# A change to a kernel

A Trainium2 kernel in raw Bass. Each change is traced through the code before it is run; then its result is given, and at the end why.

## The inputs

From the reference program:

~~~python
kernel_name = 'mk_adj_resnorm_d4_adj_128_167b89'
~~~

The reference program's inputs, by name, type and shape:

~~~text
x: float32 [64, 256, 128]
adj: float32 [256, 256]
L0_gnn_q: float32 [128, 128]
L0_gnn_k: float32 [128, 128]
L0_gnn_v: float32 [128, 128]
L1_gnn_w3_w: float32 [128, 256]
L1_gnn_w3_b: float32 [128]
L1_gnn_u3_w: float32 [128, 128]
L1_gnn_u3_b: float32 [128]
L1_gnn_w4_w: float32 [128, 256]
L1_gnn_w4_b: float32 [128]
L1_gnn_w5_w: float32 [128, 256]
L1_gnn_w5_b: float32 [128]
L1_gnn_u5_w: float32 [128, 128]
L1_gnn_u5_b: float32 [128]
L2_gnn_weight_1: float32 [128, 128, 7]
L3_gnn_psi_w: float32 [128, 128]
L3_gnn_psi_b: float32 [128]
L3_gnn_phi1_w: float32 [256, 128]
L3_gnn_phi1_b: float32 [128]
L3_gnn_phi2_w: float32 [128, 128]
L3_gnn_phi2_b: float32 [128]
~~~

## The kernel

This version passes the check below. Parts that the changes do not touch are left out, as marked.

~~~python
from contextlib import ExitStack
import concourse.bass as bass
from concourse import mybir
ALU = mybir.AluOpType
ACT = mybir.ActivationFunctionType
F32 = mybir.dt.float32
F32R = mybir.dt.float32r
EPS = 1e-5
def wait_count(eng, sem, count):
    if not isinstance(count, int) or count > 0:
        eng.wait_ge(sem, count)
def weave(first, second, behind):
    at = None
    for s in first:
        if at is None and s >= behind[0]:
            at = next(second)
        while at is not None and at < len(behind) and behind[at] <= s:
            at = next(second)
        yield s
    yield from second
def adj_resnorm_d4_kernel(nc, t, out):
    BATCHES, N, D = t["x"].shape
    assert D == 128 and N == 256
    KC = N // 128
    GB = 2
    TILES = GB * KC
    COLS = GB * N
    GROUPS = BATCHES // GB
    STEPS = 5
    SCORE = 1.0 / (8.0 * float(D) ** 0.5)
    x_view = t["x"].rearrange("b (c p) d -> p (b c) d", p=128)
    out_view = out.rearrange("b (c p) d -> p (b c) d", p=128)
    with ExitStack() as top:
        def keep(name, shape, dt=F32):
            return top.enter_context(nc.sbuf_tensor(name, shape, dt))
        psum = top.enter_context(nc.psum_tensor("psum", [128, 8, 512], F32))
        x1_dram = nc.dram_tensor("x1_dram", [GROUPS, 128, COLS], F32, kind="Internal").ap()
        h_dram = nc.dram_tensor("h_dram", [GROUPS, 128, COLS], F32, kind="Internal").ap()
# ... lines 39 to 71 left out
                def _(sp):
                    both = weave(attention["sync"](sp), gated["sync"](sp), [31])
                    for _ in weave(both, conv["sync"](sp), [150, 150, 159, 162]):
                        pass
                @block.gpsimd
                def _(pool):
                    both = weave(attention["gpsimd"](pool), gated["gpsimd"](pool), [31, 32, 33, 34])
                    for _ in weave(both, conv["gpsimd"](pool), [155, 159, 162]):
                        pass
                @block.tensor
                def _(pe):
                    both = weave(attention["tensor"](pe), gated["tensor"](pe), [31, 32, 33, 34])
                    for _ in weave(both, conv["tensor"](pe), [154, 158, 162]):
                        pass
                @block.scalar
                def _(act):
                    both = weave(attention["scalar"](act), gated["scalar"](act), [31, 32, 33, 34])
                    for _ in weave(both, conv["scalar"](act), [154, 156, 158, 160, 162]):
                        pass
                @block.vector
                def _(dve):
                    both = weave(attention["vector"](dve), gated["vector"](dve), [31.5, 32.5, 33.5, 34.5])
                    for _ in weave(both, conv["vector"](dve), [154, 158, 162]):
                        pass
def combine_stats(dve, stats, moments, parts, var_eps, parts_done, terms_done, var_done, n):
    D = 128
    dve.tensor_tensor(moments[:, :, :], stats[:, :, 0:3], stats[:, :, 3:6], ALU.add)
    dve.tensor_tensor(parts[:, 0, :], stats[:, :, 1], stats[:, :, 4], ALU.subtract).then_inc(parts_done, 1)
    dve.wait_ge(parts_done, n + 1)
    dve.tensor_scalar(parts[:, 1, :], moments[:, :, 2], 1.0 / D, EPS, ALU.mult, ALU.add)
    dve.scalar_tensor_tensor(out=parts[:, 2, :], in0=parts[:, 0, :], scalar=0.25, in1=parts[:, 0, :],
                             op0=ALU.mult, op1=ALU.mult)
    dve.tensor_scalar(moments[:, :, 1], moments[:, :, 1], -0.5, None, ALU.mult).then_inc(terms_done, 1)
    dve.wait_ge(terms_done, n + 1)
    dve.tensor_tensor(var_eps, parts[:, 1, :], parts[:, 2, :], ALU.add).then_inc(var_done, 1)
def attention_layer(nc, t, psum, env, ctx):
    KC, N, D, GB, TILES, COLS, GROUPS = (env[k] for k in ("KC", "N", "D", "GB", "TILES", "COLS", "GROUPS"))
# ... lines 109 to 112 left out
    wg_hi, wg_lo, ug_hi, ug_lo, psi_row = (env[k] for k in ("wg_hi", "wg_lo", "ug_hi", "ug_lo", "psi_row"))
    wc_hi, wc_lo, phi1m_hi, phi1m_lo, phi1x_hi, phi1x_lo = (
        env[k] for k in ("wc_hi", "wc_lo", "phi1m_hi", "phi1m_lo", "phi1x_hi", "phi1x_lo"))
    U, R = 8, 4
    LAG_S, LAG_MASK, LAG_OUT, LAG_COMBINE, LAG_NORM, LAG_STORE = 1, 2, 3, 4, 5, 6
    PEELED = 1
    def sb(name, shape, dt=F32):
        return ctx.enter_context(nc.sbuf_tensor(name, shape, dt))
    def sem(name):
        return ctx.enter_context(nc.semaphore(name))
    x_in = sb("x_in", [128, U, TILES, D])
    x_t = sb("x_t", [128, 2, COLS])
    xt_hi = sb("xt_hi", [128, 2, COLS], F32R)
    xt_lo = sb("xt_lo", [128, 2, COLS], F32R)
    p_hi = sb("p_hi", [128, 2, COLS], F32R)
    p_lo = sb("p_lo", [128, 2, COLS], F32R)
    qk_hi = sb("qk_hi", [128, D], F32R)
    qk_lo = sb("qk_lo", [128, D], F32R)
    shift = sb("shift", [128, 2, TILES])
    HALF = TILES // 2
    xv = sb("xv", [128, R, TILES, 132])
    cap = sb("cap", [128, 2 * COLS])
    e = sb("e", [128, R, TILES, N])
    y = sb("y", [128, R, TILES, D])
    x1 = sb("x1", [128, 2, TILES, D])
    den = sb("den", [128, 2, TILES])
    stats = sb("stats", [128, 2, TILES, 6])
    mv = sb("mv", [128, 2, TILES, 2])
    negmean = sb("negmean", [128, 2, TILES])
    rstd = sb("rstd", [128, 2, TILES])
    var_eps = sb("var_eps", [128, 2, TILES])
    minus_half = sb("minus_half", [128, TILES])
    half_set, var_done = sem("half_set"), sem("var_done")
    idle = sb("idle", [128, COLS], mybir.dt.bfloat16)
    idle_set = sem("idle_set")
    q_in, k_in = sb("q_in", [128, D]), sb("k_in", [128, D])
    qk_t = sb("qk_t", [128, 2, D])
    w_in = sb("w_in", [128, 3, 2 * D])
    u_in = sb("u_in", [128, 2, D])
    w_sum = sb("w_sum", [128, 3, D])
    w_dif = sb("w_dif", [128, D])
    conv_in = sb("conv_in", [128, D * 7])
    wcat = sb("wcat", [128, 4, D])
    phi1m = sb("phi1m", [128, D])
    phi1x = sb("phi1x", [128, D])
    row_in = sb("row_in", [128, 1, D])
    row_hi = sb("row_hi", [128, 1, D], F32R)
    B_XT, B_P, B_XV, B_S, B_O = 0, 1, 3, 4, 6
    x_loaded = [sem(f"x_loaded{i}") for i in range(U)]
    x1_out = [sem(f"x1_out{i}") for i in range(2)]
    ones_set = sem("ones_set")
    xt_mm, p_mm, xv_mm, s_mm, o_mm = (sem(n) for n in ("xt_mm", "p_mm", "xv_mm", "s_mm", "o_mm"))
    xt_done, xt_hi_done, xt_lo_done, p_hi_done, p_lo_done, xv_done, cap_done, exp_done = (
        sem(n) for n in ("xt_done", "xt_hi_done", "xt_lo_done", "p_hi_done", "p_lo_done", "xv_done", "cap_done", "exp_done"))
    shift_done, x1_half_done, qk_hi_done = sem("shift_done"), sem("x1_half_done"), sem("qk_hi_done")
    e_done, den_done, y_done, stats_done, mv_done, rstd_done, x1_done = (
        sem(n) for n in ("e_done", "den_done", "y_done", "stats_done", "mv_done", "rstd_done", "x1_done"))
    qk_loaded, v_loaded, adj_loaded, w_loaded, conv_loaded, rows_loaded, rest_loaded = (
        sem(n) for n in ("qk_loaded", "v_loaded", "adj_loaded", "w_loaded", "conv_loaded", "rows_loaded", "rest_loaded"))
    ident_zero, ident_done, rows_clear = sem("ident_zero"), sem("ident_done"), sem("rows_clear")
    qk_turned, qk_t_done, qk_mm, qk_done, adj_turned, adj_t_done = (
        sem(n) for n in ("qk_turned", "qk_t_done", "qk_mm", "qk_done", "adj_turned", "adj_t_done"))
    phi1m_loaded, wcat_done, wc_hi_done = sem("phi1m_loaded"), sem("wcat_done"), sem("wc_hi_done")
    w_summed, w_ready, w_turned, w_hi_done, row_hi_done, row_lo_done = (
        sem(n) for n in ("w_summed", "w_ready", "w_turned", "w_hi_done", "row_hi_done", "row_lo_done"))
    B_QKT, B_QK, B_ADJ, B_U, B_W = 4, 5, 6, 7, 2
    def run(eng, slot, lags, between=None, second=None):
        for s in range(PEELED * U):
            slot(s // U, s % U)
            if second is not None:
                second(s // U, s % U)
            if between is not None:
                between(s)
        with eng.Fori(PEELED, GROUPS // U - 1) as it:
            for u in range(U):
                slot(it, u)
                if second is not None:
                    second(it, u)
        for s in range(GROUPS - U, GROUPS + lags):
            slot(s // U, s % U)
            if second is not None:
                yield s - 0.5
                second(s // U, s % U)
            yield s
    def live(it, u, lag):
        return not isinstance(it, int) or 0 <= it * U + u - lag < GROUPS
    def sync(sp):
        def slot(it, u):
# ... lines 201 to 204 left out
            if live(it, u, LAG_STORE):
# ... lines 206 to 208 left out
                sp.dma_start(x1_dram[bass.ds(n, 1), :, :].rearrange("o p c -> (o p) c"),
                             x1[:, q, :, :].rearrange("p i d -> p (i d)")).then_inc(x1_out[q], 16)
            if isinstance(it, int) and s == 0:
                sp.dma_start(adj_n[:, :, :], t["adj"].rearrange("(c p) m -> p c m", p=128)).then_inc(adj_loaded, 16)
# ... lines 213 to 216 left out
                    sp.dma_start(u_in[:, i, :], t[name]).then_inc(w_loaded, 16)
                for i, name in enumerate(("L1_gnn_w4_b", "L1_gnn_w3_b", "L1_gnn_w5_b", "L1_gnn_u3_b", "L1_gnn_u5_b")):
                    sp.dma_start(bias_cols[:, i:i + 1], t[name].rearrange("(p o) -> p o", o=1)).then_inc(w_loaded, 16)
            if isinstance(it, int) and s == 3:
                sp.dma_start(conv_in[:, :], t["L2_gnn_weight_1"].rearrange("i o k -> i (o k)")).then_inc(conv_loaded, 16)
                sp.wait_ge(rows_clear, 1)
                for row in (0, 32):
                    sp.dma_start(row_in[row:row + 1, 0, :], t["L3_gnn_psi_b"].rearrange("(o d) -> o d", o=1))\
                      .then_inc(rows_loaded, 16)
                sp.dma_start(env["psi"][:, :], t["L3_gnn_psi_w"]).then_inc(rest_loaded, 16)
                sp.dma_start(phi1m[:, :], t["L3_gnn_phi1_w"][0:D, :]).then_inc(phi1m_loaded, 16)
                sp.dma_start(env["phi2_b"][:, :], t["L3_gnn_phi2_b"].rearrange("(o d) -> o d", o=1).broadcast_to([128, D]))\
                  .then_inc(rest_loaded, 16)
                sp.dma_start(phi1x[:, :], t["L3_gnn_phi1_w"][D:2 * D, :]).then_inc(phi1m_loaded, 16)
                sp.dma_start(env["phi2"][:, :], t["L3_gnn_phi2_w"]).then_inc(rest_loaded, 16)
                sp.dma_start(bias_cols[:, 5:6], t["L3_gnn_phi1_b"].rearrange("(p o) -> p o", o=1)).then_inc(rest_loaded, 16)
        yield from run(sp, slot, LAG_STORE)
        sp.wait_ge(rest_loaded, 16 * 4)
        for q in range(2):
            sp.wait_ge(x1_out[q], 16 * GROUPS // 2)
    def gpsimd(pool):
        pool.memset(ident[:, :], 0.0).then_inc(ident_zero, 1)
        pool.wait_ge(ident_zero, 1)
        pool.affine_select(out=ident[:, :], in_=ident[:, :], compare_op=ALU.not_equal, fill=1.0, base=0,
                           pattern=[[-1, 128]], channel_multiplier=1).then_inc(ident_done, 1)
        pool.memset(row_in[:, :, :], 0.0).then_inc(rows_clear, 1)
        pool.memset(xv[:, :, :, D:D + 1], 1.0).then_inc(ones_set, 1)
        pool.memset(minus_half[:, :], -0.5).then_inc(half_set, 1)
        pool.memset(ones[:, :].bitcast(F32), 1.0)
        pool.wait_ge(half_set, 1)
        def prepare(s):
            if s == 0:
                pool.wait_ge(w_loaded, 16 * 10)
                for i, src in enumerate((1, 2, 0)):
                    op = pool.tensor_tensor(w_sum[:, i, :], w_in[:, src, 0:D], w_in[:, src, D:2 * D], ALU.add)
                op.then_inc(w_summed, 1)
                pool.wait_ge(w_summed, 1)
                pool.tensor_tensor(w_dif[:, :], w_sum[:, 2, :], w_sum[:, 0, :], ALU.subtract).then_inc(w_ready, 1)
                pool.tensor_tensor(bias_cols[:, 6:8], bias_cols[:, 0:2], bias_cols[:, 3:4].broadcast_to([128, 2]), ALU.add)
                pool.tensor_tensor(bias_cols[:, 8:9], bias_cols[:, 2:3], bias_cols[:, 4:5], ALU.add)
            if s == 1:
                pool.wait_ge(adj_loaded, 16)
                pool.tensor_tensor(adj_sq_hi[:, :, :], adj_n[:, :, :], adj_n[:, :, :], ALU.mult)
            if s == 2:
                pool.wait_ge(conv_loaded, 16)
                by_power = conv_in[:, :].rearrange("p (o k) -> p k o", k=7)
                pool.tensor_copy(wcat[:, 3, :], by_power[:, 0, :])
                for j in range(1, 4):
                    op = pool.tensor_tensor(wcat[:, 3 - j, :], by_power[:, j, :], by_power[:, j + 3, :], ALU.add)
                op.then_inc(wcat_done, 1)
            if s == 3:
                pool.wait_ge(wcat_done, 1)
                pool.tensor_copy(wc_hi[:, :, :], wcat[:, :, :]).then_inc(wc_hi_done, 1)
                pool.wait_ge(phi1m_loaded, 32)
                pool.tensor_copy(phi1m_hi[:, :], phi1m[:, :]).then_inc(wc_hi_done, 1)
                pool.tensor_copy(phi1x_hi[:, :], phi1x[:, :]).then_inc(wc_hi_done, 1)
                pool.wait_ge(rows_loaded, 32)
                pool.tensor_copy(row_hi[:, :, :], row_in[:, :, :]).then_inc(row_hi_done, 1)
            if s == 4:
                pool.wait_ge(wc_hi_done, 3)
                pool.tensor_tensor(wc_lo[:, :, :], wcat[:, :, :], wc_hi[:, :, :].bitcast(F32), ALU.subtract)
            if s == 5:
                pool.tensor_tensor(phi1m_lo[:, :], phi1m[:, :], phi1m_hi[:, :].bitcast(F32), ALU.subtract)
                pool.tensor_tensor(phi1x_lo[:, :], phi1x[:, :], phi1x_hi[:, :].bitcast(F32), ALU.subtract)
            if s == 6:
                wide = [128, TILES, D]
                pool.wait_ge(row_hi_done, 1)
                pool.tensor_tensor(psi_row[:, :, :], row_in[:, :, :].broadcast_to(wide),
                                   row_hi[:, :, :].bitcast(F32).broadcast_to(wide), ALU.subtract).then_inc(row_lo_done, 1)
                pool.wait_ge(row_lo_done, 1)
                pool.tensor_copy(psi_row[0:1, :, :], row_hi[0:1, :, :].bitcast(F32).broadcast_to([1, TILES, D]))
        def slot(it, u):
            s = it * U + u
            if live(it, u, 0):
                pool.wait_ge(xt_done, s + 1)
                wait_count(pool, s_mm, s - 1)
            if live(it, u, LAG_NORM):
                n, q = s - LAG_NORM, (u - LAG_NORM) % 2
                pool.wait_ge(rstd_done, n + 1)
                wait_count(pool, x1_half_done, n - 1)
                pool.tensor_tensor(shift[:, q, :], negmean[:, q, :], rstd[:, q, :], ALU.mult).then_inc(shift_done, 1)
            if live(it, u, 0):
                pool.tensor_copy(xt_hi[:, u % 2, :], x_t[:, u % 2, :]).then_inc(xt_hi_done, 1)
            if live(it, u, LAG_MASK):
                n, r = s - LAG_MASK, (u - LAG_MASK) % R
                pool.wait_ge(exp_done, n + 1)
                if isinstance(it, int) and n == 0:
                    pool.wait_ge(adj_t_done, 1)
                eb = e[:, r, :, :].rearrange("p (b k) n -> p b (k n)", b=GB)
                mask = adj_t[:, :, :].rearrange("p (o k) n -> p o (k n)", o=1).broadcast_to([128, GB, KC * N])
                pool.tensor_tensor(eb, eb, mask, ALU.mult).then_inc(e_done, 1)
            if live(it, u, LAG_COMBINE):
                n, q = s - LAG_COMBINE, (u - LAG_COMBINE) % 2
                pool.wait_ge(var_done, n + 1)
                wait_count(pool, x1_done, n - 1)
                wait_count(pool, x1_half_done, n - 1)
                pool.tensor_tensor(rstd[:, q, :], var_eps[:, q, :], minus_half[:, :], ALU.pow).then_inc(rstd_done, 1)
        yield from run(pool, slot, LAG_NORM, prepare)
    def tensor(pe):
        def slot(it, u):
            s = it * U + u
            if live(it, u, 0):
                pe.wait_ge(x_loaded[u], (it + 1) * 16)
                wait_count(pe, xt_lo_done, s)
                for i in range(TILES):
                    mm = pe.transpose(psum[:, B_XT, i * 128:(i + 1) * 128], x_in[:, u, i, :], ident[:, :])
                mm.then_inc(xt_mm, 1)
            if live(it, u, LAG_OUT):
                n, r = s - LAG_OUT, (u - LAG_OUT) % R
                pe.wait_ge(e_done, n + 1)
                pe.wait_ge(xv_done, n + 1)
                if isinstance(it, int) and n == 0:
                    pe.wait_ge(ones_set, 1)
                wait_count(pe, y_done, n)
                for b in range(GB):
                    for c in range(KC):
                        for k in range(KC):
                            mm = pe.matmul(psum[:, B_O + b, c * N:c * N + D + 1],
                                           e[:, r, b * KC + k, c * 128:(c + 1) * 128],
                                           xv[:, r, b * KC + k, 0:D + 1], start=(k == 0), stop=(k == KC - 1))
                mm.then_inc(o_mm, 1)
            if live(it, u, LAG_S):
                n, q = s - LAG_S, (u - LAG_S) % 2
                pe.wait_ge(p_lo_done, n + 1)
                wait_count(pe, cap_done, n)
                for b in range(GB):
                    for k in range(KC):
                        i = b * KC + k
                        dst = psum[:, B_S + b, k * N:(k + 1) * N]
                        tile, cols = slice(i * 128, (i + 1) * 128), slice(b * N, (b + 1) * N)
                        pe.matmul(dst, xt_hi[:, q, tile], p_hi[:, q, cols], start=True, stop=False)
                        pe.matmul(dst, xt_lo[:, q, tile], p_hi[:, q, cols], start=False, stop=False)
                        mm = pe.matmul(dst, xt_hi[:, q, tile], p_lo[:, q, cols], start=False, stop=True)
                mm.then_inc(s_mm, 1)
            if live(it, u, 0):
                pe.wait_ge(xt_done, s + 1)
# ... lines 353 to 358 left out
                mm.then_inc(xv_mm, 1)
                pe.wait_ge(xt_lo_done, s + 1)
                if isinstance(it, int) and s == 0:
                    pe.wait_ge(qk_done, 1)
                pe.matmul(psum[:, B_P, :], qk_hi[:, :], xt_hi[:, u % 2, :], start=True, stop=False)
                pe.matmul(psum[:, B_P, :], qk_lo[:, :], xt_hi[:, u % 2, :], start=False, stop=False)
                pe.matmul(psum[:, B_P, :], qk_hi[:, :], xt_lo[:, u % 2, :], start=False, stop=True).then_inc(p_mm, 1)
        def weights(s):
            if s != 1:
                return
            pe.wait_ge(w_ready, 1)
            for i in range(2):
                pe.transpose(psum[:, B_U, i * D:(i + 1) * D], u_in[:, i, :], ident[:, :])
            for i, w in enumerate((w_sum[:, 0, :], w_sum[:, 1, :], w_dif[:, :])):
                mm = pe.transpose(psum[:, B_W, i * D:(i + 1) * D], w, ident[:, :])
            mm.then_inc(w_turned, 1)
# ... lines 375 to 390 left out
    def scalar(act):
        def slot(it, u):
            s = it * U + u
            if live(it, u, LAG_S):
                n, q = s - LAG_S, (u - LAG_S) % 2
                act.wait_ge(p_mm, n + 1)
                wait_count(act, s_mm, n - 1)
                act.copy(p_hi[:, q, :], psum[:, B_P, :]).then_inc(p_hi_done, 1)
            if live(it, u, 0):
                act.wait_ge(xt_mm, s + 1)
                wait_count(act, xv_mm, s - 1)
                act.copy(x_t[:, u % 2, :], psum[:, B_XT, :]).then_inc(xt_done, 1)
            if live(it, u, LAG_MASK):
                n, r = s - LAG_MASK, (u - LAG_MASK) % R
                act.wait_ge(cap_done, n + 1)
                wait_count(act, o_mm, n - R + 1)
                act.activation(e[:, r, :, :].rearrange("p i n -> p (i n)"), cap[:, :], ACT.Exp,
                               scale=8.0).then_inc(exp_done, 1)
            if live(it, u, LAG_NORM):
                n, q = s - LAG_NORM, (u - LAG_NORM) % 2
                act.wait_ge(shift_done, n + 1)
                if not isinstance(it, int):
                    act.wait_ge(x1_out[q], it * (16 * U // 2) + 16 * ((u - LAG_NORM) // 2))
                elif n >= 2:
                    act.wait_ge(x1_out[q], 16 * (n // 2))
                for i in range(HALF, TILES):
                    op = act.activation(x1[:, q, i, :], y[:, (u - LAG_NORM) % R, i, :], ACT.Identity,
                                        bias=shift[:, q, i:i + 1], scale=rstd[:, q, i:i + 1])
                op.then_inc(x1_half_done, 1)
            if live(it, u, LAG_S):
                n = s - LAG_S
                act.wait_ge(s_mm, n + 1)
                wait_count(act, exp_done, n)
                act.activation(cap[:, :], psum[:, B_S:B_S + GB, :].rearrange("p b n -> p (b n)"), ACT.Tanh,
                               scale=SCORE).then_inc(cap_done, 1)
            if live(it, u, 0):
                act.wait_ge(xv_mm, s + 1)
                wait_count(act, o_mm, s - R + 1)
                act.copy(xv[:, u % R, :, 0:D], psum[:, B_XV, :].rearrange("p (i d) -> p i d", d=D)).then_inc(xv_done, 1)
        act.dma_start(q_in[:, :], t["L0_gnn_q"]).then_inc(qk_loaded, 16)
        act.dma_start(k_in[:, :], t["L0_gnn_k"]).then_inc(qk_loaded, 16)
        act.dma_start(v[:, :], t["L0_gnn_v"]).then_inc(v_loaded, 16)
        yield from run(act, slot, LAG_NORM)
    def vector(dve):
        def slot(it, u):
            s = it * U + u
            if live(it, u, LAG_COMBINE):
                dve.wait_ge(stats_done, s - LAG_COMBINE + 1)
                wait_count(dve, shift_done, s - LAG_COMBINE - 1)
                wait_count(dve, x1_done, s - LAG_COMBINE - 1)
            if live(it, u, LAG_S):
                n, q = s - LAG_S, (u - LAG_S) % 2
                dve.wait_ge(p_hi_done, n + 1)
                wait_count(dve, s_mm, n - 1)
                dve.tensor_tensor(p_lo[:, q, :], psum[:, B_P, :], p_hi[:, q, :].bitcast(F32),
                                  ALU.subtract).then_inc(p_lo_done, 1)
            if live(it, u, LAG_COMBINE):
                n, q = s - LAG_COMBINE, (u - LAG_COMBINE) % 2
                for i in range(TILES):
                    op = dve.bn_aggr(mv[:, q, i, 0:2], stats[:, q, i, :])
                op.then_inc(mv_done, 1)
                dve.wait_ge(mv_done, n + 1)
                dve.tensor_scalar(var_eps[:, q, :], mv[:, q, :, 1], EPS, None, ALU.add)
                dve.tensor_scalar(negmean[:, q, :], mv[:, q, :, 0], -1.0, None, ALU.mult).then_inc(var_done, 1)
            if live(it, u, LAG_OUT):
                n, r, q = s - LAG_OUT, (u - LAG_OUT) % R, (u - LAG_OUT) % 2
                dve.wait_ge(o_mm, n + 1)
                sums = psum[:, B_O:B_O + GB, :].rearrange("p b (c n) -> p (b c) n", c=KC)
                wait_count(dve, x1_half_done, n - 3)
                dve.reciprocal(den[:, q, :], sums[:, :, D]).then_inc(den_done, 1)
                dve.wait_ge(den_done, n + 1)
                for i in range(TILES):
                    op = dve.scalar_tensor_tensor(out=y[:, r, i, :], in0=sums[:, i, 0:D], scalar=den[:, q, i:i + 1],
                                                  in1=x_in[:, (u - LAG_OUT) % U, i, :], op0=ALU.mult, op1=ALU.add)
                op.then_inc(y_done, 1)
            if live(it, u, 0):
                dve.wait_ge(xt_hi_done, s + 1)
                wait_count(dve, s_mm, s - 1)
                dve.tensor_tensor(xt_lo[:, u % 2, :], psum[:, B_XT, :], xt_hi[:, u % 2, :].bitcast(F32),
                                  ALU.subtract).then_inc(xt_lo_done, 1)
            if live(it, u, LAG_OUT):
                dve.wait_ge(y_done, n + 1)
                for i in range(TILES):
                    op = dve.bn_stats(stats[:, q, i, :], y[:, r, i, :])
                op.then_inc(stats_done, 1)
        def normalise(it, u):
            s = it * U + u
            if live(it, u, LAG_NORM):
                n, q = s - LAG_NORM, (u - LAG_NORM) % 2
                dve.wait_ge(rstd_done, n + 1)
                if not isinstance(it, int):
                    dve.wait_ge(x1_out[q], it * (16 * U // 2) + 16 * ((u - LAG_NORM) // 2))
                elif n >= 2:
                    dve.wait_ge(x1_out[q], 16 * (n // 2))
                for i in range(HALF):
                    op = dve.tensor_scalar(x1[:, q, i, :], y[:, (u - LAG_NORM) % R, i, :], negmean[:, q, i:i + 1], rstd[:, q, i:i + 1],
                                           ALU.add, ALU.mult)
                op.then_inc(x1_done, 1)
        dve.memset(idle[:, :], 0.0).then_inc(idle_set, 1)
        dve.wait_ge(qk_turned, 1)
        dve.tensor_copy(qk_t[:, :, :], psum[:, B_QKT, 0:2 * D].rearrange("p (k n) -> p k n", k=2)).then_inc(qk_t_done, 1)
        dve.wait_ge(qk_mm, 1)
        dve.tensor_copy(qk_hi[:, :], psum[:, B_QK, 0:D]).then_inc(qk_hi_done, 1)
        dve.wait_ge(qk_hi_done, 1)
        dve.tensor_tensor(qk_lo[:, :], psum[:, B_QK, 0:D], qk_hi[:, :].bitcast(F32), ALU.subtract).then_inc(qk_done, 1)
        dve.wait_ge(adj_turned, 1)
        dve.tensor_copy(adj_t[:, :, :], psum[:, B_ADJ, :].rearrange("p (k n) -> p k n", k=KC)).then_inc(adj_t_done, 1)
        dve.tensor_copy(adj_t_hi[:, :, :], psum[:, B_ADJ, :].rearrange("p (k n) -> p k n", k=KC))
        def weights(s):
            if s != 1:
                return
            dve.wait_ge(w_turned, 1)
            dve.tensor_copy(ug_hi[:, :, :], psum[:, B_U, 0:2 * D].rearrange("p (k n) -> p k n", k=2)).then_inc(w_hi_done, 1)
            dve.tensor_copy(wg_hi[:, :, :], psum[:, B_W, 0:3 * D].rearrange("p (k n) -> p k n", k=3)).then_inc(w_hi_done, 1)
            dve.wait_ge(w_hi_done, 2)
            dve.tensor_tensor(ug_lo[:, :, :], psum[:, B_U, 0:2 * D].rearrange("p (k n) -> p k n", k=2),
                              ug_hi[:, :, :].bitcast(F32), ALU.subtract)
            dve.tensor_tensor(wg_lo[:, :, :], psum[:, B_W, 0:3 * D].rearrange("p (k n) -> p k n", k=3),
                              wg_hi[:, :, :].bitcast(F32), ALU.subtract)
        dve.wait_ge(adj_t_done, 1)
        yield from run(dve, slot, LAG_NORM, weights, second=normalise)
    programs = {"sync": sync, "gpsimd": gpsimd, "tensor": tensor, "scalar": scalar, "vector": vector}
    return programs, {"x1_out": x1_out, "xt_done": xt_lo_done, "pt_done": p_lo_done, "xv_done": xv_done,
                      "cap_done": cap_done, "att_y_done": y_done}
def gated_layer(nc, psum, env, ctx):
    KC, N, D, GB, TILES, COLS, GROUPS, STEPS = (env[k] for k in ("KC", "N", "D", "GB", "TILES", "COLS", "GROUPS", "STEPS"))
# ... lines 517 to 520 left out
    B_R_COL, B_Z, B_C = bias[:, 6:7], bias[:, 7:8], bias[:, 8:9]
    G = 8
    SETS = GROUPS // G
    SET_SLOTS = STEPS * G
    SLOTS = SETS * SET_SLOTS
    def sb(name, shape, dt=F32):
        return ctx.enter_context(nc.sbuf_tensor(name, shape, dt))
    def sem(name):
        return ctx.enter_context(nc.semaphore(name))
    x1 = sb("g_x1", [128, G, TILES, D])
    h = sb("h", [128, G, COLS])
    h_hi = sb("h_hi", [128, 2, COLS], F32R)
# ... lines 533 to 541 left out
    B_HN, B_M, B_R, B_GATE = 0, 1, 2, 4
    B_CAND = (3, 6)
# ... lines 544 to 547 left out
        sem(n) for n in ("hn_hi_done", "hn_lo_done", "m_hi_done", "m_lo_done", "r_done", "z_done", "c_done"))
    h_hi_done, h_lo_done, rh_hi_done, rh_lo_done = (
        sem(n) for n in ("h_hi_done", "h_lo_done", "rh_hi_done", "rh_lo_done"))
    rh_done, dif_done, inc_done, h_done = (sem(n) for n in ("rh_done", "dif_done", "inc_done", "h_done"))
    def run(eng, slot, lags):
        for g in range(G):
            yield g
            slot(0, g, 0)
        with eng.Fori(G, SET_SLOTS, G) as base:
            for g in range(G):
                slot(base, g, None)
        with eng.Fori(1, SETS - 1) as k:
            for g in range(G):
                slot(k * SET_SLOTS, g, k)
            with eng.Fori(G, SET_SLOTS, G) as step:
                for g in range(G):
                    slot(k * SET_SLOTS + step, g, None)
        last = (SETS - 1) * SET_SLOTS
        for g in range(G):
            slot(last, g, SETS - 1)
        with eng.Fori(last + G, SLOTS - G, G) as base:
            for g in range(G):
                slot(base, g, None)
        for s in range(SLOTS - G, SLOTS + lags):
            slot(s // G * G, s % G, None)
            yield s
    def live(base, g, lag):
        return not isinstance(base, int) or 0 <= base + g - lag < SLOTS
    earlier = {}
    def sync(sp):
        def load(g, k):
            sp.dma_start(x1[:, g, :, :].rearrange("p i d -> p (i d)"),
                         x1_dram[bass.ds(k * G + g, 1), :, :].rearrange("o p c -> (o p) c")).then_inc(x1_loaded[g], 16)
        def store(g, k):
            sp.wait_ge(h_done, k * SET_SLOTS + (SET_SLOTS - G + g + 1))
            sp.dma_start(h_dram[bass.ds(k * G + g, 1), :, :].rearrange("o p c -> (o p) c"), h[:, g, :])\
              .then_inc(h_out[g], 16)
# ... lines 585 to 604 left out
    def gpsimd(pool):
        def slot(base, g, k):
# ... lines 607 to 610 left out
            if live(base, g, 3):
# ... lines 612 to 614 left out
                pool.tensor_tensor(rh_lo[:, q, :], rh[:, q, :], rh_hi[:, q, :].bitcast(F32),
                                   ALU.subtract).then_inc(rh_lo_done, 1)
            if live(base, g, 1):
                q = (g - 1) % 2
                pool.tensor_copy(h_hi[:, q, :], h[:, (g - 1) % G, :]).then_inc(h_hi_done, 1)
                pool.wait_ge(h_hi_done, s)
                pool.tensor_tensor(h_lo[:, q, :], h[:, (g - 1) % G, :], h_hi[:, q, :].bitcast(F32),
                                   ALU.subtract).then_inc(h_lo_done, 1)
        yield from run(pool, slot, 3)
    def tensor(pe):
        def slot(base, g, k):
            s = base + g
            if live(base, g, 0):
                if k is not None:
                    pe.wait_ge(x1_loaded[g], k * 16 + 16)
                else:
# ... lines 631 to 634 left out
                for i in range(TILES):
                    src = x1[:, g, i, :] if k is not None else h[:, g, i * 128:(i + 1) * 128]
                    mm = pe.transpose(psum[:, B_HN, i * 128:(i + 1) * 128], src, ident[:, :])
                mm.then_inc(hn_mm, 1)
# ... lines 639 to 691 left out
    def scalar(act):
        def slot(base, g, k):
            s = base + g
            if live(base, g, 0):
                act.wait_ge(hn_mm, s + 1)
                wait_count(act, m_mm, s - 1)
                if k is not None:
                    if not (isinstance(k, int) and k == 0):
                        act.wait_ge(h_out[g], k * 16)
                    act.copy(h[:, g, :], psum[:, B_HN, :])
                    act.copy(hn_hi[:, g % 2, :, :], x1[:, g, :, :]).then_inc(hn_hi_done, 1)
                else:
                    act.copy(hn_hi[:, g % 2, :, :].rearrange("p i d -> p (i d)"), psum[:, B_HN, :]).then_inc(hn_hi_done, 1)
# ... lines 705 to 726 left out
    def vector(dve):
        def slot(base, g, k):
            s = base + g
            hg, cb = h[:, (g - 4) % G, :], psum[:, B_CAND[(g - 4) % 2], :]
            if live(base, g, 4):
                dve.wait_ge(c_done, s - 3)
                dve.tensor_tensor(cb, cb, hg, ALU.subtract).then_inc(dif_done, 1)
            if live(base, g, 0):
                dve.wait_ge(hn_hi_done, s + 1)
                src = x1[:, g, :, :].rearrange("p i d -> p (i d)") if k is not None else psum[:, B_HN, :]
                dve.tensor_tensor(hn_lo[:, g % 2, :, :].rearrange("p i d -> p (i d)"), src,
                                  hn_hi[:, g % 2, :, :].rearrange("p i d -> p (i d)").bitcast(F32),
                                  ALU.subtract).then_inc(hn_lo_done, 1)
            if live(base, g, 4):
                dve.wait_ge(dif_done, s - 3)
                dve.wait_ge(z_done, s - 3)
                dve.tensor_tensor(cb, cb, z[:, (g - 4) % 2, :], ALU.mult).then_inc(inc_done, 1)
            if live(base, g, 1):
                dve.wait_ge(m_hi_done, s)
                dve.tensor_tensor(m_lo[:, (g - 1) % 4, :], psum[:, B_M, :], m_hi[:, (g - 1) % 4, :].bitcast(F32),
                                  ALU.subtract).then_inc(m_lo_done, 1)
            if live(base, g, 2):
                q = (g - 2) % 2
                dve.wait_ge(r_done, s - 1)
                wait_count(dve, rh_lo_done, s - 3)
                dve.tensor_tensor(rh[:, q, :], psum[:, B_R, :], h[:, (g - 2) % G, :],
                                  ALU.mult).then_inc(rh_done, 1)
            if live(base, g, 4):
                dve.wait_ge(inc_done, s - 3)
                dve.tensor_tensor(hg, cb, hg, ALU.add).then_inc(h_done, 1)
        yield from run(dve, slot, 4)
    programs = {"sync": sync, "gpsimd": gpsimd, "tensor": tensor, "scalar": scalar, "vector": vector}
# ... lines 759 to 761 left out
def graph_conv_layers(nc, psum, env, ctx, earlier):
    KC, N, D, GB, TILES, COLS, GROUPS = (env[k] for k in ("KC", "N", "D", "GB", "TILES", "COLS", "GROUPS"))
# ... lines 764 to 769 left out
    U = 4
    PEELED = 2
    L_T2, L_W, L_X3, L_F, L_Y3, L_RES = 1, 2, 3, 4, 5, 6
    LN0, LN2, LN1 = 0, 1, 2
    BATCH = 3 * TILES
    def sb(name, shape, dt=F32):
        return ctx.enter_context(nc.sbuf_tensor(name, shape, dt))
    def sem(name):
        return ctx.enter_context(nc.semaphore(name))
    ht = sb("ht", [128, 2, COLS])
    x1 = sb("c_x1", [128, 2, TILES, D])
    y1 = sb("c_y1", [128, 2, TILES, D])
    x2 = sb("x2", [128, 4, TILES, D])
# ... lines 783 to 801 left out
    moments = sb("c_moments", [128, 2, BATCH, 3])
    negmean = sb("c_negmean", [128, 2, BATCH])
    parts = sb("c_parts", [128, 3, BATCH])
    var_eps = sb("c_var_eps", [128, 2, BATCH])
    rstd = sb("c_rstd", [128, 2, BATCH])
    shift = sb("c_shift", [128, 2, BATCH])
    minus_half = sb("c_minus_half", [128, BATCH])
    B_C = (0, 4)
    B_T1, B_T23, B_F, B_M = 7, 2, 3, 6
    GATED = earlier["slots"]
# ... lines 812 to 815 left out
    y1_mm, x2t_mm, x3t_mm, f_mm, msg_mm, hid_mm, o_mm = (
        sem("c_" + n) for n in ("y1_mm", "x2t_mm", "x3t_mm", "f_mm", "msg_mm", "hid_mm", "o_mm"))
# ... lines 818 to 826 left out
    bn_done = [sem(f"c_bn_done{i}") for i in range(3)]
    parts_done, terms_done, var_done, rstd_done, rstd_x3_done, shift_done = (
        sem("c_" + n) for n in ("parts_done", "terms_done", "var_done", "rstd_done", "rstd_x3_done", "shift_done"))
    def run(eng, slot, lags, second=None):
        for s in range(PEELED * U):
            yield s if second is None else 2 * s
            slot(s // U, s % U)
            if second is not None:
                yield 2 * s + 1
                second(s // U, s % U)
        with eng.Fori(PEELED, GROUPS // U) as it:
            for u in range(U):
                slot(it, u)
                if second is not None:
                    second(it, u)
        for u in range(lags):
            slot(GROUPS // U + u // U, u % U)
    def live(it, u, lag):
        return not isinstance(it, int) or 0 <= it * U + u - lag < GROUPS
    def upto(count):
        return min(count, GROUPS) if isinstance(count, int) else count
    def flat(ap):
        return ap.rearrange("p i d -> p (i d)")
    def tile(b, c):
        return c * GB + b
    def cols(i):
        return slice(i * 128, (i + 1) * 128)
    def x2t_bank(it, n):
        return B_T1 if isinstance(it, int) and n == 0 else B_T23
    def power(j):
        pair, half = (3 - j) // 2, (3 - j) % 2
        return psum[:, B_C[pair]:B_C[pair] + 2, half * 256:half * 256 + 256]
    def by_block(ap):
        return ap.rearrange("p (c b) d -> p c (b d)", c=KC)
# ... lines 861 to 881 left out
    def gpsimd(pool):
        pool.memset(minus_half[:, :], -0.5).then_inc(half_set, 1)
        pool.wait_ge(half_set, 1)
        def slot(it, u):
            s, p = it * U + u, u % 2
            if live(it, u, L_F):
# ... lines 888 to 892 left out
                pool.tensor_tensor(x3b[:, (u - L_F) % 2, :, :], x3[:, (u - L_F) % 4, :, :],
                                   phi2_b[:, :].rearrange("p (o d) -> p o d", o=1).broadcast_to([128, TILES, D]),
                                   ALU.add).then_inc(x3b_done, 1)
                pool.tensor_copy(x3t_hi[:, :], x3t[:, :]).then_inc(x3t_hi_done, 1)
                pool.wait_ge(x3t_hi_done, n + 1)
                pool.tensor_tensor(x3t_lo[:, :], x3t[:, :], x3t_hi[:, :].bitcast(F32), ALU.subtract).then_inc(x3t_lo_done, 1)
            pool.wait_ge(var_done, s + 1)
            if live(it, u, L_X3):
                early = slice(LN1 * TILES, BATCH)
# ... lines 902 to 904 left out
            if late.start < late.stop:
                pool.tensor_tensor(rstd[:, p, late], var_eps[:, p, late], minus_half[:, late], ALU.pow).then_inc(rstd_done, 1)
                pool.wait_ge(rstd_done, s + 1)
                pool.tensor_tensor(shift[:, p, late], negmean[:, p, late], rstd[:, p, late], ALU.mult).then_inc(shift_done, 1)
        yield from run(pool, slot, L_Y3)
    def tensor(pe):
        def weights(q, pair, c):
            for which, w in ((x2t_hi, wc_hi), (x2t_hi, wc_lo), (x2t_lo, wc_hi)):
                for b in range(GB):
                    dst = psum[:, B_C[pair] + c, :].rearrange("p (j b d) -> p j b d", j=2, b=GB)[:, :, b, :]
                    mm = pe.matmul(dst, which[:, q, cols(tile(b, c))], w[:, 2 * pair:2 * pair + 2, :],
                                   start=(b == 0 and which is x2t_hi and w is wc_hi), stop=(which is x2t_lo),
                                   skip_group_check=True)
            return mm
        def spread(n, level):
            pe.wait_ge(c_lo_done[level], n + 1)
            for c in range(KC):
                dst = power(2 - level)[:, c, :]
                for k in range(KC):
                    lhs = adj_hi[:, k, c * 128:(c + 1) * 128]
                    pe.matmul(dst, lhs, flat(c_hi[:, level, k * GB:(k + 1) * GB, :]), start=False, stop=False,
                              skip_group_check=True)
                    mm = pe.matmul(dst, lhs, flat(c_lo[:, level, k * GB:(k + 1) * GB, :]), start=False,
                                   stop=(k == KC - 1), skip_group_check=True)
            mm.then_inc(a_mm[level], 1)
# ... lines 930 to 1019 left out
    def scalar(act):
        def inner_hi(n, level, ready):
            act.wait_ge(ready, n + 1)
            wait_count(act, a_mm[level], n)
            act.copy(by_block(c_hi[:, level, :, :]), power(3 - level)).then_inc(c_hi_done[level], 1)
        def slot(it, u):
# ... lines 1026 to 1037 left out
            if live(it, u, L_RES):
                n, p, q = s - L_RES, (u - 1) % 2, u % 2
                act.wait_ge(shift_done, n + L_Y3 + 1)
                if not isinstance(it, int) or n >= 2:
                    act.wait_ge(res_out[q], it * (16 * U // 2) + 16 * ((u - L_RES) // 2))
# ... lines 1043 to 1066 left out
        def normalise_x2(it, u):
            s = it * U + u
            if live(it, u, 0):
                p = u % 2
                act.wait_ge(shift_done, s + 1)
                wait_count(act, y2_done, s - 3)
                for i in range(TILES):
                    j = LN0 * TILES + i
                    op = act.activation(x2[:, u % 4, i, :], y1[:, u % 2, i, :], ACT.Identity,
                                        bias=shift[:, p, j:j + 1], scale=rstd[:, p, j:j + 1])
                op.then_inc(x2_done, 1)
        yield from run(act, slot, L_RES, normalise_x2)
    def vector(dve):
        dve.memset(stats[:, :, :], 0.0).then_inc(stats_clear, 1)
        dve.wait_ge(stats_clear, 1)
        def inner_lo(n, level):
            dve.wait_ge(c_hi_done[level], n + 1)
            dve.tensor_tensor(by_block(c_lo[:, level, :, :]), power(3 - level),
                              by_block(c_hi[:, level, :, :]).bitcast(F32), ALU.subtract).then_inc(c_lo_done[level], 1)
        def moments_of(which, src):
            for i in range(TILES):
                op = dve.bn_stats(stats[:, which * TILES + i, :], src(i))
            op.then_inc(bn_done[which], 1)
        def slot(it, u):
            s, p = it * U + u, u % 2
            w, m = s - L_W, s - L_F
            if live(it, u, L_Y3):
# ... lines 1094 to 1097 left out
                dve.tensor_tensor(flat(y3[:, q, :, :]), psum[:, B_M, :], flat(x3b[:, q, :, :]),
                                  ALU.add).then_inc(y3_done, 1)
                dve.wait_ge(y3_done, n + 1)
                moments_of(LN2, lambda i: y3[:, q, i, :])
            if live(it, u, L_W):
                inner_lo(w, 0)
            if live(it, u, L_F):
                dve.wait_ge(f_hi_done, m + 1)
                dve.scalar_tensor_tensor(out=flat(f_lo[:, :, :]), in0=psum[:, B_F, :], scalar=0.0,
                                         in1=flat(f_hi[:, :, :]).bitcast(F32), op0=ALU.max,
                                         op1=ALU.subtract).then_inc(f_lo_done, 1)
            if live(it, u, 0):
                dve.wait_ge(y1_mm, s + 1)
                wait_count(dve, x2_done, s - 1)
                dve.tensor_tensor(y1[:, u % 2, :, :].rearrange("p (c b) d -> p c b d", c=KC),
                                  psum[:, B_T1, :].rearrange("p (c b d) -> p c b d", c=KC, b=GB),
                                  x1[:, u % 2, :, :].rearrange("p (b c) d -> p c b d", b=GB),
                                  ALU.add).then_inc(y1_done, 1)
                dve.wait_ge(y1_done, s + 1)
                moments_of(LN0, lambda i: y1[:, u % 2, i, :])
# ... lines 1118 to 1123 left out
            dve.tensor_tensor(moments[:, p, :, :], stats[:, :, 0:3], stats[:, :, 3:6], ALU.add)
            dve.tensor_tensor(parts[:, 0, :], stats[:, :, 1], stats[:, :, 4], ALU.subtract).then_inc(parts_done, 1)
            dve.wait_ge(parts_done, s + 1)
            dve.tensor_scalar(parts[:, 1, :], moments[:, p, :, 2], 1.0 / D, EPS, ALU.mult, ALU.add)
            dve.scalar_tensor_tensor(out=parts[:, 2, :], in0=parts[:, 0, :], scalar=0.25, in1=parts[:, 0, :],
                                     op0=ALU.mult, op1=ALU.mult)
            dve.tensor_scalar(negmean[:, p, :], moments[:, p, :, 1], -0.5, None, ALU.mult).then_inc(terms_done, 1)
            dve.wait_ge(terms_done, s + 1)
            dve.tensor_tensor(var_eps[:, p, :], parts[:, 1, :], parts[:, 2, :], ALU.add).then_inc(var_done, 1)
            if live(it, u, L_F):
                dve.wait_ge(msg_hi_done, m + 1)
                dve.tensor_tensor(msg_lo[:, :], psum[:, B_M, :], msg_hi[:, :].bitcast(F32),
                                  ALU.subtract).then_inc(msg_lo_done, 1)
            if live(it, u, L_W):
                inner_lo(w, 2)
# ... lines 1139 to 1146 left out
            if live(it, u, L_T2):
# ... lines 1148 to 1150 left out
                dve.tensor_tensor(x2t_lo[:, q, :], psum[:, x2t_bank(it, n), :], x2t_hi[:, q, :].bitcast(F32),
                                  ALU.subtract).then_inc(x2t_lo_done, 1)
            if live(it, u, L_W):
                dve.wait_ge(a_mm[2], w + 1)
                wait_count(dve, x3_done, w)
                dve.tensor_tensor(by_block(y2[:, :, :]), power(0), by_block(x2[:, (u - L_W) % 4, :, :]),
                                  ALU.add).then_inc(y2_done, 1)
                dve.wait_ge(y2_done, w + 1)
                moments_of(LN1, lambda i: y2[:, i, :])
        yield from run(dve, slot, L_Y3)
    return {"sync": sync, "gpsimd": gpsimd, "tensor": tensor, "scalar": scalar, "vector": vector}
_INS = ["x", "adj", "L0_gnn_q", "L0_gnn_k", "L0_gnn_v", "L1_gnn_w3_w", "L1_gnn_w3_b", "L1_gnn_u3_w", "L1_gnn_u3_b",
        "L1_gnn_w4_w", "L1_gnn_w4_b", "L1_gnn_w5_w", "L1_gnn_w5_b", "L1_gnn_u5_w", "L1_gnn_u5_b", "L2_gnn_weight_1",
        "L3_gnn_psi_w", "L3_gnn_psi_b", "L3_gnn_phi1_w", "L3_gnn_phi1_b", "L3_gnn_phi2_w", "L3_gnn_phi2_b"]
def kernel(**inputs):
# ... lines 1166 to 1171 left out
    for name in _INS:
        a = _np.ascontiguousarray(inputs[name])
        arrays[f"in_{name}_dram"] = a
        args[name] = nc.dram_tensor(f"in_{name}_dram", a.shape, _mybir.dt.from_np(a.dtype), kind="ExternalInput").ap()
    shape = inputs["x"].shape
    out = nc.dram_tensor("out_dram", shape, _mybir.dt.float32, kind="ExternalOutput").ap()
# ... lines 1178 to 1181 left out
~~~

## The check

Each version is built for the chip and then run in the instruction-level simulator with its race detector on. The run must end, and the outputs must be finite and agree with the reference within bounds. A version can fail by a data race, a semaphore race, a deadlock, NaN or inf, wrong values, a read of memory that it has not written, or a refusal by the build. The simulator fills memory that was never written with NaN and refuses most reads of bytes that still belong to an earlier tile. The race detector takes semaphore waits and drains, with what follows from them, as order. Queue order serves between TensorE's matmuls and transposes, except in the row-tile case below; on another engine it does not order a compute instruction's write after an earlier compute instruction's read, whatever the distance. It also counts as data races, when nothing orders them, two engines on one PSUM bank and 32-partition quadrant, reads included; two matmuls from different row tiles of one tiling mode into one bank and quadrant; and two Pool instructions in which different Q7 cores both read or both write the same 16 partitions, the cores being counted from each operand's start partition. A wait on an engine's compute instruction covers its earlier compute instructions. Most reads of SBUF or PSUM bytes last written under another tensor's name are refused, padding included.

## Change 1, to the kernel above

~~~diff
--- before.py
+++ after.py
@@ -137,7 +137,7 @@
     x1 = sb("x1", [128, 2, TILES, D])
     den = sb("den", [128, 2, TILES])
     stats = sb("stats", [128, 2, TILES, 6])
-    mv = sb("mv", [128, 2, TILES, 2])
+    mv = psum[:, 7, D + 16:D + 16 + 4 * TILES].rearrange("p (q i k) -> p q i k", q=2, k=2)
     negmean = sb("negmean", [128, 2, TILES])
     rstd = sb("rstd", [128, 2, TILES])
     var_eps = sb("var_eps", [128, 2, TILES])
~~~

### Trace

1. There is one hunk. `mv`, formerly an SBUF tensor [128, 2, TILES, 2], becomes a view of `psum`, bank 7, starting at column D+16 = 144. With TILES = 4 it spans 4·4 = 16 fp32 columns, 144 to 159, as (q=2, i=4, k=2). Semaphores and the indices of its users are unchanged.

2. Who uses `mv`? Only the vector engine: `dve.bn_aggr(mv[:, q, i, 0:2], stats[:, q, i, :])`, then after `dve.wait_ge(mv_done, n + 1)` the two reads `mv[:, q, :, 1]` and `mv[:, q, :, 0]`. VectorE may write PSUM in 4-byte dtypes; this is fp32. Each reading `tensor_scalar` has one PSUM tensor input and an SBUF output. Shapes split as 16 = 2·4·2, so the view is legal. The wait on `mv_done` closes the read after write.

3. Who else uses bank 7 in this layer? `B_XT, B_P, B_XV, B_S, B_O = 0, 1, 3, 4, 6`, and the output matmul writes `psum[:, B_O + b, c * N:c * N + D + 1]`. For b=1 that is bank 7, columns 0..128 (c=0) and 256..384 (c=1). Columns 144..159 are not written by it, so bytes do not overlap. `B_U` is also 7: two transposes cover columns 0..255 in setup.

4. Does setup overwrite live `mv`? The transposes into `B_U` are issued by `weights(1)` on the tensor engine, and the vector engine waits `w_turned` in its own `weights(1)`, before its slot 4, where the first `bn_aggr` stands. That overlap closes on `dve.wait_ge(w_turned, 1)`. Data is written under `mv` before its first read in every slot.

5. Does `start=` damage `mv`? The Trainium skill's PSUM page says `first_mm` clears bits of the bank and not data, and the VectorE data lies outside matmul output columns. So values at 144..159 survive by that rule, provided accesses do not collide.

6. Now the question of collision: the same page says that TensorE writing and VectorE accessing one bank and quadrant at once is an error, disjoint columns included. So `bn_aggr` and the `mv` reads must be ordered against every output matmul on bank 7.
 Vector slot s, in order: p_lo(s-1), bn_aggr(s-4), the `mv` reads, then `dve.wait_ge(o_mm, n + 1)` for n = s-3, reciprocal, y(s-3), xt_lo(s), bn_stats(s-3).
 Tensor slot s: transposes(s) after `wait_count(pe, xt_lo_done, s)`, then output matmuls of n = s-3 after `e_done`, `xv_done` and `wait_count(pe, y_done, n)`.

7. Hand run, slot 4. Vector: waits `stats_done` >= 1 and `p_hi_done` >= 4, subtracts p_lo(3), issues bn_aggr(0) into bank 7, and only afterwards waits `o_mm` >= 2. Tensor: transposes(4) need `xt_lo_done` >= 4, incremented in vector slot 3; the matmuls of n=1 need `e_done` >= 2, `xv_done` >= 2, `y_done` >= 1. y(0) was finished in vector slot 3, before xt_lo(3) and bn_stats(0). So nothing makes o matmul(1) follow bn_aggr(0).

8. Is the reverse order enforced? bn_aggr(0) waits on p_hi(3), which follows `p_mm` of tensor slot 3. The output matmuls of n=1 come in tensor slot 4, later than that. `s_mm` for p_lo(3) needs only 2. None requires `o_mm` >= 2. Could `e_done` >= 2 carry the vector engine's progress? It comes from the mask of group 1, whose chain through `exp_done` and `cap_done` leads back to S(1) and p_lo(1), issued in vector slot 2, well before bn_aggr(0). `xv_done` >= 2 rests on `xv_mm` and earlier work. No path closes either direction.

9. Middle trip, s = 20: matmul(17) needs `y_done` >= 17, met in vector slot 19; bn_aggr(16) sits in vector slot 20 before the `o_mm` >= 18 wait. The gap repeats. Last trip: s = GROUPS+2, the last output group, shows the same pair. By contrast, matmul(s-2) waits on y(s-3), issued after bn_aggr(s-4), so that pair is ordered.

10. Other uses: the gated and conv layers interleave, and conv has `B_T1` = 7; its first slots start near s = 154, under left-out waits, so nothing is claimed there. No semaphore count changed, so no deadlock or semaphore race arises from this hunk.

11. Weighing: the only fault is the unordered access of bank 7, all four quadrants, between the tensor engine's output matmuls of n+1 and the vector engine's `bn_aggr` and `mv` reads of n. It stands from slot 4 on, irrespective of timing. A data race by bank conflict is the forecast.

Verdict before the run: it fails with a data race (chance of passing: 3 in 100).

### Result

The version failed with a data race.

~~~text
PsumBankConflict: PSUM bank conflict (core 0): DVE WRITE(psum) and the earlier PE WRITE(psum) both use PSUM bank 7, partitions 0-31, and nothing orders them: the earlier instruction is PE instruction #121 and engine DVE is only synchronized with PE instructions through #109.
Prior Instruction I-1940 :  PE Matmult out=[dt.float32@psum_set+3840:[[4096, 128], [1, 129]]] in=[dt.float32@xv_set+924:[[2112, 128], [1, 129]], dt.float32@e_set+1920:[[4096, 128], [1, 128]]] start_tensor_calc=False stop_tensor_calc=True tile_size=(128, 128) tile_position=(0, 0)  update:S[o_mm]++1
Current Instruction I-8405 : DVE BNStatsAggregate out=[dt.float32@psum_set+3728:[[4096, 128], [1, 2]]] in=[dt.float32@stats_set:[[48, 128], [1, 6]]] 
~~~

## Trying a fix

Step 7 names this pair: psum 3728 is bank 7, column 144, in bn_aggr(0); PE #121 writes 3840, column 256, for group 1, while DVE is synchronized only through #109. The vector engine must have the `o_mm` count before `bn_aggr`; step 9 orders the next matmuls.

~~~diff
--- before.py
+++ after.py
@@ -447,4 +447,6 @@
             if live(it, u, LAG_COMBINE):
                 n, q = s - LAG_COMBINE, (u - LAG_COMBINE) % 2
+                if live(it, u, LAG_OUT):
+                    dve.wait_ge(o_mm, s - LAG_OUT + 1)
                 for i in range(TILES):
                     op = dve.bn_aggr(mv[:, q, i, 0:2], stats[:, q, i, :])
~~~

Output matmuls of s-3 now precede `bn_aggr`, and those of s-2 wait for y(s-3), issued after the `mv` reads. The awaited matmuls need the mask of group s-3 and y(s-4), not this slot's statistics, so no deadlock appears. The guard drops the wait at GROUPS+3, where no output group remains. Conv's later use of bank 7 probably follows through `x1_out` and the gated loads; left-out waits there are the remaining risk. Chance of passing: 90 in 100.

The patched version passed the check.

The run confirms that the patched version passes; it was not run on a chip. The patch cures the fault and keeps `mv` in PSUM, giving up the freedom of `bn_aggr` of group s-4 to overlap the output matmuls of group s-3. "The vector engine must have the `o_mm` count before `bn_aggr`" is too strong: a wait of those matmuls on `var_done`, which the last reader of `mv` increments, would give the reverse order. A wait on `mv_done` would cover `bn_aggr` but not the `mv` reads. The forecast's conv remark rested on left-out lines.

## Why change 1 failed

The rule that decides is the check's, that two engines on one PSUM bank and quadrant need an order whatever the columns. Before the change `mv` was an SBUF tensor, so `bn_aggr` and its readers touched no bank. A run on a chip could go wrong: the Trainium skill's PSUM page says such overlapping accesses raise `PSUM_COLLISION` and mostly drop the VectorE write. Whether they overlap in time is not run.

The trace in hindsight. Steps 6 to 8 decided it, and they hold. The message's 109 and 121 differ by 12, exactly the 4 transposes and 8 output matmuls of slot 4, so the hand run named the very pair that failed. Step 10 rested on left-out lines for the conv layer and claimed nothing there; the pass of the patched version showed no fault in that place. The message has the matmul as the earlier instruction, which agrees with step 8 that no wait held it behind `bn_aggr`.

To carry over. When a VectorE scratch buffer moves into unused columns of a PSUM bank that matmuls write, check that a wait orders each of its accesses against every matmul into that bank and quadrant, because disjoint columns do not separate the engines.
